# A change to a kernel

A Trainium2 kernel in raw Bass. Each change is traced through the code before it is run; then its result is given, and at the end why.

## The inputs

From the reference program:

~~~python
kernel_name = 'mk_prb_d1_jaxref_r8_603534'
_drawn_inputs = setup_inputs
def setup_inputs(seed: int=0):
    np.random.seed(seed)
    _w = jnp.asarray
    def _L0_attn_setup():
        import jax, jax.numpy as jnp
        import numpy as np
        N_HEAD = 16
        MIN_CTX = 32
        FULL_CTX = 128
        def _pruning_ratio(T):
            if T < MIN_CTX:
                return 1.0
            if T >= FULL_CTX:
                return 0.2
            progress = (T - MIN_CTX) / (FULL_CTX - MIN_CTX)
            return 0.5 - 0.3 * progress
        key = jax.random.key(seed)
        ks = jax.random.split(key, 3)
        B, T, C = (2, 256, 128)
        x = jax.random.normal(ks[0], (B, T, C), jnp.float32)
        w_attn = jax.random.normal(ks[1], (3 * C, C), jnp.float32) * 0.02
        b_attn = jnp.zeros((3 * C,), jnp.float32)
        w_proj = jax.random.normal(ks[2], (C, C), jnp.float32) * 0.02
        b_proj = jnp.zeros((C,), jnp.float32)
        return {'x': x, 'w_attn': w_attn, 'b_attn': b_attn, 'w_proj': w_proj, 'b_proj': b_proj}
    _L0_attn_in = _L0_attn_setup()
    def _L0_ffn_setup():
        import jax, jax.numpy as jnp
        import numpy as np
        B, S, D_MODEL, D_FF, E, R, TOP_K = (4, 256, 128, 512, 8, 16, 2)
        key = jax.random.key(seed)
        ks = jax.random.split(key, 9)
        sd = 1.0 / np.sqrt(D_MODEL)
        return {'hidden_states': jax.random.normal(ks[0], (B, S, D_MODEL), jnp.float32), 'wi': jax.random.normal(ks[1], (D_FF, D_MODEL), jnp.float32) * sd, 'bi': jax.random.normal(ks[2], (D_FF,), jnp.float32) * 0.01, 'wo': jax.random.normal(ks[3], (D_MODEL, D_FF), jnp.float32) * (1.0 / np.sqrt(D_FF)), 'bo': jax.random.normal(ks[4], (D_MODEL,), jnp.float32) * 0.01, 'lora_A': jax.random.normal(ks[5], (E, R, D_MODEL), jnp.float32) * sd, 'lora_B': jax.random.normal(ks[6], (E, D_FF, R), jnp.float32) * 0.02, 'gate_w': jax.random.normal(ks[7], (E, D_MODEL), jnp.float32) * sd, 'gate_b': jax.random.normal(ks[8], (E,), jnp.float32) * 0.01}
    _L0_ffn_in = _L0_ffn_setup()
    _d = {'L0_attn_x': _L0_attn_in['x'], 'L0_attn_w_attn': _L0_attn_in['w_attn'], 'L0_attn_b_attn': _L0_attn_in['b_attn'], 'L0_attn_w_proj': _L0_attn_in['w_proj'], 'L0_attn_b_proj': _L0_attn_in['b_proj'], 'L0_ffn_wi': _L0_ffn_in['wi'], 'L0_ffn_bi': _L0_ffn_in['bi'], 'L0_ffn_wo': _L0_ffn_in['wo'], 'L0_ffn_bo': _L0_ffn_in['bo'], 'L0_ffn_lora_A': _L0_ffn_in['lora_A'], 'L0_ffn_lora_B': _L0_ffn_in['lora_B'], 'L0_ffn_gate_w': _L0_ffn_in['gate_w'], 'L0_ffn_gate_b': _L0_ffn_in['gate_b']}
    _x0 = _d['L0_attn_x']
    _d['L0_attn_x'] = jax.random.normal(jax.random.fold_in(jax.random.key(seed), 1), (8, 512, 128), dtype=_x0.dtype)
    del _x0
    return _d
def setup_inputs(seed=0):
    import zlib
    import numpy as np
    out = dict(_drawn_inputs(seed))
    spreads = {'L0_attn_b_attn': (0.0, 0.531), 'L0_attn_b_proj': (0.0, 0.1)}
    factors = {'L0_attn_w_attn': 8.0,
     'L0_attn_w_proj': 3.586,
     'L0_ffn_bi': 8.0,
     'L0_ffn_bo': 6.371,
     'L0_ffn_gate_b': 23.412}
    for name, (base, spread) in spreads.items():
        noise = np.random.default_rng([zlib.crc32(name.encode()), seed]).standard_normal(out[name].shape)
        drawn = base * np.exp(spread * noise) if base else spread * noise
        out[name] = jnp.asarray(drawn.astype(out[name].dtype))
    for name, factor in factors.items():
        out[name] = (out[name] * factor).astype(out[name].dtype)
    return out
~~~

## The kernel

This version passes the check below. Parts that the changes do not touch are left out, as marked.

~~~python
from contextlib import ExitStack
import concourse.bass as bass
from concourse import mybir
F32 = mybir.dt.float32
BF16 = mybir.dt.bfloat16
ALU = mybir.AluOpType
ACT = mybir.ActivationFunctionType
AX = mybir.AxisListType.X
P = 128
B, T, C = 8, 512, 128
STEPS = 4
NH, HD = 16, 8
NA = T // P
FF, NE, R = 512, 8, 16
NF = FF // P
KEEP = max(1, int(T * 0.2)) - 1
SCALE = 1.0 / HD ** 0.5
EPS = 1e-5
BIG = 1.0e30
MARK = -3.0e38
FAST = 2
SLACK = 8 * FAST
HALVINGS = 8
REACH = 1.25
AIM = KEEP - SLACK / 2 + 0.5
PADS = SLACK
ROUNDS = -(-KEEP // 8)
WIDE = PADS + T
VW = HD + 1
Q_PART = (0, 0, 1, 1, 0, 2)
K_PART = (0, 1, 0, 1, 2, 0)
STACK = 8 * len(Q_PART)
ROWS = 96
UNITS = [(a, h, 4 // w) for a, w in ((0, 1), (1, 2), (2, 4), (3, 4)) for h in range(0, NH, 4 // w)]
NU = len(UNITS)
LAST = [max(u for u in range(NU) if UNITS[u][0] == a) for a in range(NA)]
HEADS_TO = [sum(x[2] for x in UNITS[:u + 1]) for u in range(NU)]
OFF = [P * a * (a + 1) // 2 for a in range(NA + 1)]
FOFF = [sum(T - P * x for x in range(c)) for c in range(NA + 1)]
NS_RING, NT_RING, NM_RING = 3, 2, 2
NA_RING, NP_RING = 6, 4
LAG_T, LAG_P = 3, 6
TAIL = 12
HIDDEN_AT = (14, 18, 22, 26)
FFN_JOBS = [("z", 1, "act"), ("mask0", 2, "dve"), ("mask1", 3, "dve")] + \
    [(f"h{f}{j}", HIDDEN_AT[f] + j, "act") for f in range(NF) for j in range(2)] + \
    [("down", 31, "dve")]
ATT_JOBS = [(f"yt{a}", LAST[a] + LAG_P + 2, "act") for a in range(NA)] + \
    [("proj0", 39, "dve"), ("proj1", LAST[3] + LAG_P + 4, "dve")]
EARLY_JOBS = [("xt", 2, "act"), ("q", 3, "act"), ("k", 4, "act"), ("gate", 8, "dve")]
LATE_JOBS = [(f"s{c}", c, "dve") for c in range(NA)] + [("v", 4, "dve")] + \
    [(f"f{a}", 5 + a, "dve") for a in range(NA)] + [("flag", 31, "dve")]
AHEAD = 10
SEARCH_AT = 9
MARK_AT = SEARCH_AT + 2 * HALVINGS
def early_at(n):
    return NU * n - AHEAD if n else 0
def late_at(n):
    return NU * n + 5 if n else 11
SETUP_JOBS = ["w_attn", "w_in", "w_out", "lora_b", "small", "rows"]
class Plan:
    def __init__(self, steps, preps, setup):
        jobs = [(-1, (name, 0), "act") for name in SETUP_JOBS] if setup else []
        for k in range(steps):
            jobs += [(NU * k + o, (name, k), who) for name, o, who in FFN_JOBS + ATT_JOBS]
        for n in range(preps):
            jobs += [(early_at(n) + o, (name, n), who) for name, o, who in EARLY_JOBS]
            jobs += [(late_at(n) + o, (name, n), who) for name, o, who in LATE_JOBS]
        jobs.sort(key=lambda x: x[0])
        self.at, self.number, self.place, self.reads, self.last = {}, {}, {}, {}, []
        counts = {"act": 0, "dve": 0}
        for i, (t, key, who) in enumerate(jobs):
            self.at.setdefault(t, []).append(key)
            self.number[key] = i
            if key[0][0] == "h" and key[0][2] == "1":
                self.place[key] = self.place[key[0][:2] + "0", key[1]]
# ... lines 77 to 82 left out
def build(nc, x, w_attn, b_attn, w_proj, b_proj, wi, bi, wo, bo, lora_a, lora_b, gate_w, gate_b, out):
    ctx = ExitStack()
    with ctx:
        def sb(name, shape, dt=F32):
            return ctx.enter_context(nc.sbuf_tensor(name, shape, dt))
        def sem(name):
            return ctx.enter_context(nc.semaphore(name))
        ident = sb("ident", [P, P])
        ident16 = sb("ident16", [P, P], BF16)
        ones = sb("ones", [P, T])
        later = sb("later", [P, 2, T])
        causal = sb("causal", [P, P])
        minus_half = sb("minus_half", [P, NA])
        rank = sb("rank", [P, NA, NE])
        ar = sb("ar", [P, NA_RING, T])
        raw = ar[:, :, :].rearrange("p n t -> p (n t)")
        raw_attn = raw[:, 0:384].rearrange("p (t c) -> p t c", t=3)
        raw_wi = raw[:, 384:896].rearrange("p (f c) -> p f c", f=NF)
        raw_wo = raw[:, 896:1408]
        raw_b = raw[:, 1408:1920].rearrange("p (f e r) -> p f e r", f=NF, e=NE)
        raw_a = raw[:, 1920:2048]
        raw_wp = raw[:, 2048:2176]
        raw_gate = sb("raw_gate", [NE, C])
        raw_bi = sb("raw_bi", [NF, P])
        raw_bqk = sb("raw_bqk", [2, P])
        bqk_dh = sb("bqk_dh", [2, P])
        bias_row = sb("bias_row", [1, P + NE])
        bp_row = sb("bp_row", [1, C])
        bo_row = sb("bo_row", [1, C])
        bo2_row = sb("bo2_row", [1, C])
        wq = sb("wq", [C, P])
        wk = sb("wk", [C, P])
        wv = sb("wv", [C, P])
        wi_t = sb("wi_t", [C, FF])
        wo_t = sb("wo_t", [P, NF, C])
        b_t = sb("b_t", [NE * R, FF])
        a_t = sb("a_t", [C, NE * R])
        wp_t = sb("wp_t", [P, C])
        gate_t = sb("gate_t", [C, NE])
        bi_col = sb("bi_col", [P, NF])
        bqk_col = sb("bqk_col", [P, 2])
        bias_b = sb("bias_b", [P, P + NE])
        xs = sb("xs", [P, 2, NA, C])
        stats = sb("stats", [P, NA, 6])
        mv = sb("mv", [P, NA, 2])
        var = sb("var", [P, NA])
        rstd = sb("rstd", [P, NA])
        xn = sb("xn", [P, NA, C])
        xnt = sb("xnt", [C, 2, T])
        qk32 = sb("qk32", [P, 2, T])
        parts = sb("parts", [P, 2, 3, T], BF16)
        qs = sb("qs", [ROWS, 2, NH, T], BF16)
        ks = sb("ks", [ROWS, 2, NH, T], BF16)
        va = sb("va", [P, 2, NA, NH * VW])
        s0 = sb("s0", [P, FOFF[NA]])
        ft = sb("ft", [P, FOFF[NA]])
        nf = sb("nf", [P, OFF[NA]])
        work = sb("work", [P, NA, WIDE])
        junk = sb("junk", [P, 2, T], BF16)
        greatest = sb("greatest", [P, NA])
        halves = sb("halves", [P, HALVINGS, NA])
        cut = sb("cut", [P, NA])
        above = sb("above", [P, NA])
        step_to = sb("step_to", [P, NA])
        count = sb("count", [P, NA])
        bad = sb("bad", [P, 2, NA])
        flag = sb("flag", [1, 1])
        flag_i = sb("flag_i", [1, 1], mybir.dt.int32)
        pads01 = sb("pads01", [P, NA, PADS])
        query = sb("query", [P, NA])
        reach = sb("reach", [P, NA])
        all_low = sb("all_low", [P, NA])
        few = sb("few", [P, NA])
        pad_no = sb("pad_no", [P, NA, PADS])
        top8 = sb("top8", [P, NA, 8])
        mask = sb("mask", [P, 2, OFF[NA]])
        logit = sb("logit", [P, NA, NE])
        less = sb("less", [P, NA, NE + 1])
        expd = sb("expd", [P, NA, NE + 1])
        eq = sb("eq", [P, NA, NE])
        tie = sb("tie", [P, NA, NE])
        hot = sb("hot", [P, 2, NA, NE])
        best = sb("best", [P, 4, NA])
        den = sb("den", [P, NA])
        vsum = sb("vsum", [P, 2, NA])
        rest = sb("rest", [P, 2, T])
        hot_x = sb("hot_x", [P, 2, 2, NA, NE * R], BF16)
        z = sb("z", [P, T])
        zm = sb("zm", [P, 2, T])
        h = sb("h", [P, 4, T])
        hsum = sb("hsum", [P, NF, T])
        down = sb("down", [P, NA, C])
        mx = sb("mx", [P, NA_RING, 4])
        pr = sb("pr", [P, NP_RING, T])
        rec = sb("rec", [P, NH])
        y = sb("y", [P, NA, NH, HD])
        yt = sb("yt", [P, NA, P])
        res = sb("res", [P, NA, C])
        def bank(name):
            return ctx.enter_context(nc.psum_tensor(name, [P, 512], F32))
        ps_s = [bank(f"ps_s{i}") for i in range(NS_RING)]
        ps_t = [bank(f"ps_t{i}") for i in range(NT_RING)]
        ps_o = bank("ps_o")
        ps_m = [bank(f"ps_m{i}") for i in range(NM_RING)]
        names = ["w_in", "x_in", "const", "w_prep", "scored", "masked", "shifted", "turned", "weighed",
# ... lines 188 to 205 left out
        def run_block(i, steps, preps, setup=False):
            plan = Plan(steps, preps, setup)
            into = (lambda n: 0) if setup else (lambda n: (n + 1) % 2)
            end = NU * max(steps, preps) + TAIL
            def early(t):
                return [(n, t - early_at(n)) for n in range(preps) if t >= early_at(n)]
            def late(t):
                return [(n, t - late_at(n)) for n in range(preps) if t >= late_at(n)]
            def full(name, k):
                return plan.number[name, k] + 1
            def wait_full(eng, name, k):
                eng.wait_ge(m_full, full(name, k))
            def wait_read(eng, name, k):
                who, n = plan.reads[name, k]
                eng.wait_ge(act_read if who == "act" else dve_read, n)
            def m_bank(name, k):
                return ps_m[plan.place[name, k] % NM_RING]
            with nc.Block() as block:
                def store(sp, k, part):
                    wait_read(sp, ("proj0", "proj1")[part], k)
                    lo, hi = ((0, NA - 1), (NA - 1, NA))[part]
                    b = i * STEPS + k
                    sp.dma_start(out_d[bass.ds(b, 1), :, lo:hi, :].rearrange("o p a c -> p (o a) c"),
                                 res[:, lo:hi, :]).then_inc(stored, 16)
                @block.sync
                def _(sp):
# ... lines 232 to 249 left out
                    def fetch(n):
                        if n >= 1:
                            wait_read(sp, "down", n - 1)
                        b = i * STEPS + (1 + n)
                        if n == STEPS - 1:
                            b = (B - STEPS) - i * (B - STEPS)
                        sp.dma_start(xs[:, into(n), :, :],
                                     x_d[bass.ds(b, 1)].rearrange("o p a c -> p (o a) c")).then_inc(x_in, 16)
                    if not setup:
                        fetch(0)
                    for k in range(max(steps, preps)):
                        if k < preps:
                            for t in range(2):
# ... lines 263 to 268 left out
                                for j in range(len(part)):
                                    sp.dma_start(stack[8 * j:8 * j + 8, into(k), :, :], parts[:, t, part[j], :])\
                                        .then_inc(stacked, 16)
                        if k >= 1 and steps:
# ... lines 273 to 282 left out
                def _(pool):
                    chain = [0]
                    def link(ins):
                        chain[0] += 1
                        ins.then_inc(pool_chain, 1)
                        pool.wait_ge(pool_chain, chain[0])
                    if setup:
# ... lines 290 to 307 left out
                        link(nc.gpsimd.iota(pad_no[:, :, :], pattern=[[0, NA], [1, PADS]], base=0, channel_multiplier=0,
                                            allow_small_or_imprecise_dtypes=True))
                        nc.gpsimd.memset(va[:, :, :, :], 1.0).then_inc(const, 1)
                    def pool_early(n, e):
                        if e == 0:
# ... lines 313 to 326 left out
                    def pool_late(n, e):
# ... lines 328 to 332 left out
                        if MARK_AT + 7 <= e < MARK_AT + 7 + NA:
# ... lines 334 to 338 left out
                            if not setup:
                                pool.wait_ge(masked, NH * NA * n)
                            nc.gpsimd.tensor_tensor(mask[:, into(n), OFF[a]:OFF[a + 1]], nf[:, OFF[a]:OFF[a + 1]],
                                                    work[:, a, PADS:PADS + P * (a + 1)], ALU.add)\
                                .then_inc(mask_done, 1)
                    for t in range(end):
                        k, o = divmod(t, NU)
                        if k < steps:
                            a, h0, g = UNITS[o]
                            w = P * (a + 1)
                            for j in range(g):
                                col = ar[:, t % NA_RING, w * j:w * j + w]
                                pool.wait_ge(masked, NH * NA * k + HEADS_TO[o] - g + j + 1)
                                nc.gpsimd.tensor_scalar(col, col, -1.0, mx[:, t % NA_RING, j:j + 1], ALU.mult, ALU.add)\
                                    .then_inc(shifted, 1)
# ... lines 354 to 366 left out
                def _(act):
                    chain = [0]
                    def link(ins):
                        chain[0] += 1
                        ins.then_inc(act_chain, 1)
                    def copy(dst, src, name, k, last=True, **kw):
                        ins = nc.scalar.activation(dst, src, ACT.Identity, **kw)
                        ins.then_inc(act_read if last else act_chain, 1)
                    if setup:
                        wait_full(act, "w_attn", 0)
                        m = m_bank("w_attn", 0)
                        copy(wq[:, :].rearrange("c (d h) -> c d h", d=HD), m[:, 0:128].rearrange("c (h d) -> c d h", d=HD),
                             "w_attn", 0, False)
                        copy(wk[:, :].rearrange("c (d h) -> c d h", d=HD),
                             m[:, 128:256].rearrange("c (h d) -> c d h", d=HD), "w_attn", 0, False)
                        copy(wv[:, :], m[:, 256:384], "w_attn", 0)
                        wait_full(act, "w_in", 0)
# ... lines 384 to 398 left out
                    def act_early(n, e):
                        if e == 9:
# ... lines 401 to 404 left out
                            for j in range(2):
                                nc.scalar.activation(
                                    hot_x[:, into(n), j].rearrange("p a (e r) -> p (a e) r", r=R),
                                    hot[:, j].rearrange("p a (e o) -> p (a e) o", o=1).to_broadcast([P, NA * NE, R]),
                                    ACT.Identity).then_inc(hot_wide, 1)
# ... lines 410 to 413 left out
                    def act_late(n, e):
                        if SEARCH_AT <= e < MARK_AT and (e - SEARCH_AT) % 2 == 0:
                            r = (e - SEARCH_AT) // 2
                            act.wait_ge(halved, (HALVINGS + 1) * n + r + 1)
                            if r == 0:
                                act.wait_ge(nf_done, NA * (n + 1))
                            for a in (2, 3):
                                nc.scalar.activation(junk[:, a - 2, 0:P * (a + 1)], nf[:, OFF[a]:OFF[a + 1]], ACT.Sign,
                                                     bias=cut[:, a:a + 1], scale=-1.0, accum_out=above[:, a:a + 1])\
                                    .then_inc(counted, 1)
                    for t in range(end):
                        k, o = divmod(t, NU)
                        for name, n in plan.at.get(t, []):
                            if plan.reads[name, n][0] != "act":
                                continue
                            wait_full(act, name, n)
                            m = m_bank(name, n)
                            if name == "xt":
                                if n >= 1 and not setup:
                                    wait_full(act, f"h{NF - 1}1", n - 1)
                                copy(xnt[:, into(n), :], m[:, :], name, n)
                            elif name in ("q", "k"):
                                j = ("q", "k").index(name)
# ... lines 437 to 461 left out
                        if 0 <= u < NU * steps:
                            a, h0, g = UNITS[u % NU]
                            act.wait_ge(turned, u + 1)
                            if u >= NP_RING:
                                act.wait_ge(summed, u - NP_RING + 1)
                            w = P * (a + 1) * g
                            nc.scalar.activation(pr[:, u % NP_RING, 0:w], ps_t[u % NT_RING][:, 0:w], ACT.Exp, scale=-1.0)\
                                .then_inc(weighed, 1)
                        for n, e in early(t):
                            act_early(n, e)
                        for n, e in late(t):
                            act_late(n, e)
                @block.tensor
                def _(pe):
                    def fill(name, n):
# ... lines 477 to 479 left out
                        m = m_bank(name, n)
                        c = into(n)
                        if name == "w_attn":
                            pe.wait_ge(w_in, 16 * 16)
                            pe.wait_ge(const, 1)
                            for j in range(3):
                                last = nc.tensor.transpose(m[:, P * j:P * j + P], raw_attn[:, j, :], ident[:, :])
                        elif name == "w_in":
                            for f in range(NF):
                                last = nc.tensor.transpose(m[:, P * f:P * f + P], raw_wi[:, f, :], ident[:, :])
                        elif name == "w_out":
                            for f in range(NF):
                                last = nc.tensor.transpose(m[:, P * f:P * f + P], raw_wo[:, P * f:P * f + P], ident[:, :])
                        elif name == "lora_b":
                            for f in range(NF):
                                last = nc.tensor.transpose(m[:, P * f:P * f + P],
                                                           raw_b[:, f].rearrange("p e r -> p (e r)"), ident[:, :])
                        elif name == "small":
                            nc.tensor.transpose(m[:, 0:P], raw_a, ident[:, :])
                            nc.tensor.transpose(m[:, P:2 * P], raw_wp, ident[:, :])
                            nc.tensor.transpose(m[:, 256:264], raw_gate[:, :], ident[0:NE, 0:NE])
                            nc.tensor.transpose(m[:, 264:268], raw_bi[:, :], ident[0:NF, 0:NF])
                            pe.wait_ge(w_prep, 3)
                            last = nc.tensor.transpose(m[:, 268:270], bqk_dh[:, :], ident[0:2, 0:2])
                        elif name == "rows":
                            last = nc.tensor.matmul(m[:, 0:P + NE], ones[0:1, 0:P], bias_row[:, :], start=True, stop=True)
                        elif name == "xt":
                            pe.wait_ge(xn_done, NA * (n + 1))
                            for a in range(NA):
                                last = nc.tensor.transpose(m[:, P * a:P * a + P], xn[:, a, :], ident[:, :])
                        elif name in ("q", "k"):
                            wait_read(pe, "xt", n)
                            last = nc.tensor.matmul(m[:, :], (wq if name == "q" else wk)[:, :], xnt[:, c, :],
                                                    start=True, stop=True)
                        elif name == "v":
                            for a in range(NA):
                                last = nc.tensor.matmul(m[:, P * a:P * a + P], xnt[:, c, P * a:P * a + P], wv[:, :],
                                                        start=True, stop=True)
                        elif name == "gate":
                            if setup:
                                wait_read(pe, "small", 0)
                            for a in range(NA):
                                last = nc.tensor.matmul(m[:, NE * a:NE * a + NE], xnt[:, c, P * a:P * a + P], gate_t[:, :],
                                                        start=True, stop=True)
                        elif name[0] == "s":
                            j = int(name[1])
                            pe.wait_ge(stacked, 192 * (n + 1))
                            last = nc.tensor.matmul(m[:, 0:T - P * j], ks[:, c, 0, P * j:P * j + P], qs[:, c, 0, P * j:T],
                                                    start=True, stop=True)
                        elif name == "flag":
                            pe.wait_ge(sel, n + 1)
                            last = nc.tensor.matmul(m[0:1, 0:NA], ones[:, 0:1], bad[:, 0, :], start=True, stop=True)
                        elif name[0] == "f":
                            a = int(name[1])
                            pe.wait_ge(scanned, NA * (n + 1))
                            for j in range(a + 1):
                                at = FOFF[j] + P * (a - j)
                                last = nc.tensor.transpose(m[:, P * j:P * j + P], ft[:, at:at + P], ident[:, :])
                        elif name == "z":
                            last = nc.tensor.matmul(m[:, :], a_t[:, :], xnt[:, n % 2, :], start=True, stop=True)
                        elif name[0:4] == "mask":
                            j = int(name[4])
                            for a in range(NA):
                                last = nc.tensor.matmul(m[:, P * a:P * a + P], hot_x[:, n % 2, j, a, :], ident16[:, :],
                                                        start=True, stop=True)
                        elif name[0] == "h":
                            f, j = int(name[1]), int(name[2])
                            wait_read(pe, f"mask{j}", n)
                            if j == 0:
                                nc.tensor.matmul(m[:, :], wi_t[:, P * f:P * f + P], xnt[:, n % 2, :], start=True, stop=False)
                            else:
                                wait_read(pe, f"h{f}0", n)
                            last = nc.tensor.matmul(m[:, :], b_t[:, P * f:P * f + P], zm[:, j, :], start=False, stop=True,
                                                    skip_group_check=(j == 1))
                        elif name == "down":
                            pe.wait_ge(h_sum, NF * (n + 1))
                            for a in range(NA):
                                for f in range(NF):
                                    nc.tensor.matmul(m[:, P * a:P * a + P], hsum[:, f, P * a:P * a + P], wo_t[:, f, :],
                                                     start=(f == 0), stop=False)
                                last = nc.tensor.matmul(m[:, P * a:P * a + P], ones[0:1, 0:P], bo2_row[:, :],
                                                        start=False, stop=True)
                        elif name[0:2] == "yt":
                            a = int(name[2])
                            pe.wait_ge(normed, NA * n + a + 1)
                            last = nc.tensor.transpose(m[:, 0:P], y[:, a, :, :].rearrange("p h d -> p (h d)"), ident[:, :])
                        elif name[0:4] == "proj":
                            lo, hi = ((0, NA - 1), (NA - 1, NA))[int(name[4])]
                            wait_read(pe, f"yt{hi - 1}", n)
                            for a in range(lo, hi):
                                at = P * (a - lo)
                                nc.tensor.matmul(m[:, at:at + P], yt[:, a, :], wp_t[:, :], start=True, stop=False)
                                last = nc.tensor.matmul(m[:, at:at + P], ones[0:1, 0:P], bp_row[:, :],
                                                        start=False, stop=True)
                        last.then_inc(m_full, 1)
                    def score(u):
                        k, o = divmod(u, NU)
                        a, h0, g = UNITS[o]
                        w = P * (a + 1)
                        if o == 0 and k >= 1:
                            pe.wait_ge(stacked, 192 * k)
                        if u >= NS_RING:
                            kk, oo = divmod(u - NS_RING, NU)
                            pe.wait_ge(masked, NH * NA * kk + HEADS_TO[oo])
                        for j in range(g):
                            last = nc.tensor.matmul(ps_s[u % NS_RING][:, w * j:w * j + w], qs[:, k % 2, h0 + j, P * a:P * a + P],
                                                    ks[:, k % 2, h0 + j, 0:w], start=True, stop=True)
                        last.then_inc(scored, 1)
                    def turn(u):
                        k, o = divmod(u, NU)
                        a, h0, g = UNITS[o]
                        pe.wait_ge(shifted, NH * NA * k + HEADS_TO[o])
                        if u >= NT_RING:
                            pe.wait_ge(weighed, u - NT_RING + 1)
                        for j in range(g * (a + 1)):
                            last = nc.tensor.transpose(ps_t[u % NT_RING][:, P * j:P * j + P],
                                                       ar[:, u % NA_RING, P * j:P * j + P], ident[:, :])
                        last.then_inc(turned, 1)
                    def weigh(u):
                        k, o = divmod(u, NU)
                        a, h0, g = UNITS[o]
                        pe.wait_ge(weighed, u + 1)
                        if h0 == 0 and NA * k + a >= 1:
                            pe.wait_ge(normed, NA * k + a)
                        for j in range(g):
                            hh = h0 + j
                            for c in range(a + 1):
                                at = P * ((a + 1) * j + c)
                                last = nc.tensor.matmul(ps_o[:, VW * hh:VW * hh + VW], pr[:, u % NP_RING, at:at + P],
                                                        va[:, k % 2, c, VW * hh:VW * hh + VW], start=(c == 0), stop=(c == a))
                        last.then_inc(summed, 1)
                    if setup:
                        for name in SETUP_JOBS:
                            fill(name, 0)
                    for t in range(end):
                        for name, n in plan.at.get(t, []):
                            fill(name, n)
                        if t < NU * steps:
                            score(t)
                        if 0 <= t - LAG_T < NU * steps:
                            turn(t - LAG_T)
                        if 0 <= t - LAG_P < NU * steps:
                            weigh(t - LAG_P)
                @block.vector
                def _(dve):
                    chain = [0]
                    def link(ins):
                        chain[0] += 1
                        ins.then_inc(dve_chain, 1)
                        dve.wait_ge(dve_chain, chain[0])
                    if setup:
                        for stack in (qs, ks):
                            nc.vector.memset(stack[:, 0].rearrange("p h t -> p (h t)").bitcast(F32), 0.0)\
                                .then_inc(zeroed, 1)
                        nc.vector.memset(ones[:, :], 1.0).then_inc(w_prep, 1)
                        for e in range(NE):
                            link(nc.vector.memset(rank[:, :, e:e + 1], float(NE - e)))
                        dve.wait_ge(w_in, 16 * 16)
                        nc.vector.tensor_copy(bqk_dh[:, :].rearrange("t (d h) -> t d h", d=HD),
                                              raw_bqk[:, :].rearrange("t (h d) -> t d h", d=HD)).then_inc(w_prep, 1)
                        nc.vector.tensor_scalar(bo2_row[:, :], bo_row[:, :], 2.0, None, ALU.mult).then_inc(w_prep, 1)
                    def constants():
                        for stack in (qs, ks):
                            nc.vector.memset(stack[:, 1].rearrange("p h t -> p (h t)").bitcast(F32), 0.0)\
                                .then_inc(zeroed, 1)
                        dve.wait_ge(const, 2)
                        link(nc.vector.reciprocal(reach[:, :], query[:, :]))
                        link(nc.vector.tensor_scalar(reach[:, :], reach[:, :], REACH * KEEP, 1.0, ALU.mult, ALU.min))
                        link(nc.vector.tensor_scalar(all_low[:, :], query[:, :], KEEP + 0.5, None, ALU.is_lt))
                        for a in range(NA):
                            w = P * (a + 1)
                            link(nc.vector.memset(few[:, a:a + 1], float(w - AIM if a < 2 else w - 2 * AIM)))
                    def moments(n):
                        c = into(n)
                        dve.wait_ge(x_in, 16 * (n + 1))
                        for a in range(NA):
# ... lines 656 to 664 left out
                    def normalise(n):
                        dve.wait_ge(rooted, n + 1)
                        if n >= 1:
                            wait_full(dve, "xt", n - 1)
                        for a in range(NA):
                            nc.vector.tensor_scalar(xn[:, a, :], xs[:, into(n), a, :], mv[:, a, 0:1], rstd[:, a:a + 1],
                                                    ALU.subtract, ALU.mult).then_inc(xn_done, 1)
                    def wide(col):
                        return col.rearrange("p (a o) -> p a o", o=1).to_broadcast([P, NA, NE])
                    def choose(j):
                        link(nc.vector.tensor_reduce(best[:, j, :], logit[:, :, :], AX, ALU.max))
                        link(nc.vector.tensor_tensor(eq[:, :, :], logit[:, :, :], wide(best[:, j, :]), ALU.is_equal))
                        link(nc.vector.tensor_tensor(tie[:, :, :], eq[:, :, :], rank[:, :, :], ALU.mult))
                        link(nc.vector.tensor_reduce(best[:, 2 + j, :], tie[:, :, :], AX, ALU.max))
                        ins = nc.vector.tensor_tensor(hot[:, j], tie[:, :, :], wide(best[:, 2 + j, :]), ALU.is_equal)
                        return ins
# ... lines 681 to 700 left out
                    def share(n):
                        dve.wait_ge(exp_done, n + 1)
                        link(nc.vector.tensor_reduce(den[:, :], expd[:, :, 0:NE], AX, ALU.add))
                        link(nc.vector.reciprocal(den[:, :], den[:, :]))
                        c = into(n)
                        link(nc.vector.tensor_scalar(vsum[:, c, :], expd[:, :, NE:NE + 1].rearrange("p a o -> p (a o)"),
                                                     1.0, None, ALU.add))
                        link(nc.vector.tensor_tensor(vsum[:, c, :], vsum[:, c, :], den[:, :], ALU.mult))
# ... lines 709 to 724 left out
                    def search_start(n):
                        dve.wait_ge(dve_read, plan.reads[f"f{NA - 1}", n][1])
                        link(nc.vector.tensor_tensor(step_to[:, :], greatest[:, :], reach[:, :], ALU.mult))
                        for r in range(HALVINGS):
                            link(nc.vector.tensor_scalar(halves[:, r, :], step_to[:, :], 0.5 ** (r + 1), None, ALU.mult))
                        nc.vector.tensor_copy(cut[:, :], halves[:, 0, :]).then_inc(halved, 1)
                    def search_count(n, r):
                        dve.wait_ge(halved, (HALVINGS + 1) * n + r + 1)
                        if r == 0:
                            dve.wait_ge(nf_done, NA * (n + 1))
                            if n >= 1:
                                dve.wait_ge(mask_done, NA * n)
                        for a in (0, 1):
                            w = P * (a + 1)
                            chain[0] += 1
                            nc.vector.tensor_scalar(work[:, a, PADS:PADS + w], nf[:, OFF[a]:OFF[a + 1]], cut[:, a:a + 1],
                                                    None, ALU.is_lt, ALU.add, accum_out=above[:, a:a + 1])\
                                .then_inc(dve_chain, 1)
                    def search_step(n, r):
                        dve.wait_ge(dve_chain, chain[0])
                        dve.wait_ge(counted, 2 * HALVINGS * n + 2 * (r + 1))
                        link(nc.vector.tensor_tensor(step_to[:, :], above[:, :], few[:, :], ALU.is_ge))
                        link(nc.vector.scalar_tensor_tensor(out=step_to[:, :], in0=step_to[:, :], scalar=-0.5,
                                                            in1=halves[:, r, :], op0=ALU.add, op1=ALU.mult))
                        nc.vector.tensor_tensor(cut[:, :], cut[:, :], step_to[:, :], ALU.add).then_inc(halved, 1)
                    def under_threshold(n):
                        dve.wait_ge(halved, (HALVINGS + 1) * (n + 1))
                        link(nc.vector.scalar_tensor_tensor(out=cut[:, :], in0=all_low[:, :], scalar=-BIG / 10,
                                                            in1=cut[:, :], op0=ALU.mult, op1=ALU.add))
                        for a in range(NA):
                            chain[0] += 1
                            nc.vector.tensor_scalar(work[:, a, PADS:PADS + P * (a + 1)], nf[:, OFF[a]:OFF[a + 1]],
                                                    cut[:, a:a + 1], None, ALU.is_ge, ALU.add,
                                                    accum_out=count[:, a:a + 1]).then_inc(dve_chain, 1)
                    def in_reach():
                        dve.wait_ge(dve_chain, chain[0])
                        link(nc.vector.tensor_scalar(bad[:, 0, :], count[:, :], KEEP + 0.5, None, ALU.is_gt))
                        link(nc.vector.scalar_tensor_tensor(out=bad[:, 1, :], in0=all_low[:, :], scalar=1000.0,
                                                            in1=count[:, :], op0=ALU.mult, op1=ALU.add))
                        link(nc.vector.tensor_scalar(bad[:, 1, :], bad[:, 1, :], KEEP - SLACK - 0.5, None, ALU.is_lt))
                        nc.vector.tensor_tensor(bad[:, 0, :], bad[:, 0, :], bad[:, 1, :], ALU.add).then_inc(sel, 1)
                        link(nc.vector.tensor_scalar(count[:, :], count[:, :], SLACK - KEEP, None, ALU.add))
                        link(nc.vector.tensor_tensor(pads01[:, :, :], pad_no[:, :, :],
                                                     count[:, :].rearrange("p (a o) -> p a o", o=1)
                                                     .to_broadcast([P, NA, PADS]), ALU.is_lt))
                        link(nc.vector.tensor_scalar(work[:, :, 0:PADS], pads01[:, :, :], 3.1e38, MARK, ALU.mult, ALU.add))
                    def marks():
                        for a in range(NA):
                            chain[0] += 1
                            data = work[:, a, PADS:PADS + P * (a + 1)]
                            nc.vector.scalar_tensor_tensor(out=data, in0=data, scalar=MARK, in1=nf[:, OFF[a]:OFF[a + 1]],
                                                           op0=ALU.mult, op1=ALU.add).then_inc(dve_chain, 1)
                        dve.wait_ge(dve_chain, chain[0])
                    def one_round():
                        for a in range(NA):
                            chain[0] += 1
                            nc.vector.max(top8[:, a, :], work[:, a, 0:PADS + P * (a + 1)]).then_inc(dve_chain, 1)
                        for a in range(NA):
                            dve.wait_ge(dve_chain, chain[0] - (NA - 1) + a)
                            row = work[:, a, 0:PADS + P * (a + 1)]
                            nc.vector.match_replace(row, top8[:, a, :], row, MARK).then_inc(dve_chain, 1)
                        chain[0] += NA
                        dve.wait_ge(dve_chain, chain[0])
                    def rounds_from_scratch(n):
                        wait_full(dve, "flag", n)
                        nc.vector.tensor_reduce(flag[:, :], m_bank("flag", n)[0:1, 0:NA], AX, ALU.add).then_inc(dve_read, 1)
                        dve.wait_ge(dve_read, plan.reads["flag", n][1])
                        link(nc.vector.tensor_copy(flag_i[:, :], flag[:, :]))
                        failed = dve.value_load(flag_i[0:1, 0:1])
                        with dve.If(failed > 0):
                            dve.sem_clear(again)
                            nc.vector.memset(work[:, :, 0:PADS], MARK).then_inc(again, 1)
                            dve.wait_ge(again, 1)
                            nc.vector.memset(work[:, :, 0:8 * ROUNDS - KEEP], 1.0e37).then_inc(again, 1)
                            for a in range(NA):
                                nc.vector.tensor_copy(work[:, a, PADS:PADS + P * (a + 1)], nf[:, OFF[a]:OFF[a + 1]])\
                                    .then_inc(again, 1)
                            dve.wait_ge(again, 2 + NA)
                            with dve.Fori(0, ROUNDS):
                                dve.sem_clear(again)
                                for a in range(NA):
                                    nc.vector.max(top8[:, a, :], work[:, a, 0:PADS + P * (a + 1)]).then_inc(again, 1)
                                for a in range(NA):
                                    dve.wait_ge(again, a + 1)
                                    row = work[:, a, 0:PADS + P * (a + 1)]
                                    nc.vector.match_replace(row, top8[:, a, :], row, MARK).then_inc(again, 1)
                                dve.wait_ge(again, 2 * NA)
                    def penalties():
                        for a in range(NA):
                            data = work[:, a, PADS:PADS + P * (a + 1)]
                            nc.vector.tensor_scalar(data, data, MARK / 2, -BIG, ALU.is_gt, ALU.mult).then_inc(selected, 1)
                    for t in range(end):
                        k, o = divmod(t, NU)
                        for name, n in plan.at.get(t, []):
                            if plan.reads[name, n][0] != "dve":
                                continue
                            m = m_bank(name, n)
                            if name == "v":
                                wait_full(dve, name, n)
                                if setup:
                                    wait_read(dve, "rows", 0)
                                    dve.wait_ge(const, 2)
                                elif n >= 1:
                                    dve.wait_ge(summed, NU * n)
                                for a in range(NA):
                                    ins = nc.vector.tensor_tensor(
                                        va[:, into(n), a, :].rearrange("p (h d) -> p h d", d=VW)[:, :, 0:HD],
                                        m[:, P * a:P * a + P].rearrange("p (h d) -> p h d", d=HD),
                                        bias_b[:, 0:P].rearrange("p (h d) -> p h d", d=HD), ALU.add)
                                ins.then_inc(dve_read, 1)
                            elif name == "gate":
                                route(n)
                            elif name[0] == "s":
                                forget(n, int(name[1]))
                            elif name == "flag":
                                rounds_from_scratch(n)
                            elif name[0] == "f":
                                a = int(name[1])
                                wait_full(dve, name, n)
                                if n >= 1 and a == 0:
                                    dve.wait_ge(mask_done, NA * n)
                                nc.vector.tensor_scalar(nf[:, OFF[a]:OFF[a + 1]], m[:, 0:P * (a + 1)], -1.0, None,
                                                        ALU.mult, ALU.min, accum_out=greatest[:, a:a + 1])\
                                    .then_inc(dve_read, 1)
                            elif name[0:4] == "mask":
                                j = int(name[4])
                                wait_full(dve, name, n)
                                wait_read(dve, "z", n)
                                if n >= 1:
                                    wait_full(dve, f"h{NF - 1}1", n - 1)
                                nc.vector.tensor_tensor(zm[:, j, :], m[:, :], z[:, :], ALU.mult).then_inc(dve_read, 1)
                            elif name == "down":
                                wait_full(dve, name, n)
                                for a in range(NA):
                                    ins = nc.vector.scalar_tensor_tensor(
                                        out=down[:, a, :], in0=m[:, P * a:P * a + P], scalar=vsum[:, n % 2, a:a + 1],
                                        in1=xs[:, n % 2, a, :], op0=ALU.mult, op1=ALU.add)
                                ins.then_inc(dve_read, 1)
                            elif name[0:4] == "proj":
                                lo, hi = ((0, NA - 1), (NA - 1, NA))[int(name[4])]
                                wait_full(dve, name, n)
                                wait_read(dve, "down", n)
                                if n >= 1:
                                    dve.wait_ge(stored, 32 * n)
                                nc.vector.tensor_tensor(res[:, lo:hi, :].rearrange("p a c -> p (a c)"),
                                                        m[:, 0:P * (hi - lo)],
                                                        down[:, lo:hi, :].rearrange("p a c -> p (a c)"), ALU.add)\
                                    .then_inc(dve_read, 1)
                        if k < steps:
                            a, h0, g = UNITS[o]
                            w = P * (a + 1)
                            dve.wait_ge(scored, t + 1)
                            if t >= NA_RING:
                                dve.wait_ge(turned, t - NA_RING + 1)
                            if h0 == 0 and k >= 1:
                                dve.wait_ge(mask_done, NA * (k - 1) + a + 1)
                            for j in range(g):
                                nc.vector.tensor_tensor_reduce(
                                    out=ar[:, t % NA_RING, w * j:w * j + w], in0=ps_s[t % NS_RING][:, w * j:w * j + w],
                                    in1=mask[:, k % 2, OFF[a]:OFF[a + 1]], scale=1.0, scalar=MARK, op0=ALU.add, op1=ALU.max,
                                    accum_out=mx[:, t % NA_RING, j:j + 1]).then_inc(masked, 1)
                        for kk in range(steps):
                            for a in range(NA):
                                if t == NU * kk + LAST[a] + LAG_P:
                                    dve.wait_ge(summed, NU * kk + LAST[a] + 1)
                                    if kk >= 1:
                                        wait_full(dve, f"yt{a}", kk - 1)
                                    o3 = ps_o[:, 0:NH * VW].rearrange("p (h d) -> p h d", d=VW)
                                    link(nc.vector.reciprocal(rec[:, :].rearrange("p (h o) -> p h o", o=1),
                                                              o3[:, :, HD:VW]))
                                    nc.vector.tensor_tensor(
                                        y[:, a, :, :], o3[:, :, 0:HD],
                                        rec[:, :].rearrange("p (h o) -> p h o", o=1).to_broadcast([P, NH, HD]), ALU.mult)\
                                        .then_inc(normed, 1)
                        for n, e in early(t):
                            if e == 0:
                                moments(n)
                                if setup:
                                    constants()
                            if e == 1:
                                normalise(n)
                            if e == 10:
                                share(n)
                        for n, e in late(t):
                            if e == SEARCH_AT - 1:
                                search_start(n)
                            if SEARCH_AT <= e < MARK_AT:
                                (search_step if (e - SEARCH_AT) % 2 else search_count)(n, (e - SEARCH_AT) // 2)
                            if e == MARK_AT:
                                under_threshold(n)
                            if e == MARK_AT + 1:
                                in_reach()
                            if e == MARK_AT + 2:
                                marks()
                            if MARK_AT + 3 <= e < MARK_AT + 3 + FAST:
                                one_round()
                            if e == 32:
                                penalties()
            with nc.Block() as clear:
                @clear.sync
                def _(sp):
                    for one in s.values():
                        sp.sem_clear(one)
        run_block(0, 0, 1, setup=True)
        with nc.Fori(0, B // STEPS) as i:
            run_block(i, STEPS, STEPS)
_INS = ['L0_attn_x', 'L0_attn_w_attn', 'L0_attn_b_attn', 'L0_attn_w_proj', 'L0_attn_b_proj', 'L0_ffn_wi', 'L0_ffn_bi',
        'L0_ffn_wo', 'L0_ffn_bo', 'L0_ffn_lora_A', 'L0_ffn_lora_B', 'L0_ffn_gate_w', 'L0_ffn_gate_b']
def kernel(**inputs):
    import numpy as _np
    import concourse.bacc as _bacc
    from concourse import mybir as _mybir
    from concourse.bass_utils import run_bass_kernel_spmd as _run
    nc = _bacc.Bacc("TRN2", target_bir_lowering=False, num_devices=1)
    arrays, args = {}, []
    for name in _INS:
        a = _np.ascontiguousarray(inputs[name])
        arrays[f"in_{name}"] = a
        args.append(nc.dram_tensor(f"in_{name}", a.shape, _mybir.dt.from_np(a.dtype), kind="ExternalInput").ap())
    out = nc.dram_tensor("out", (8, 512, 128), _mybir.dt.float32, kind="ExternalOutput").ap()
# ... lines 945 to 948 left out
~~~

## The check

Each version is built for the chip and then run in the instruction-level simulator with its race detector on. The run must end, and the outputs must be finite and agree with the reference within bounds. A version can fail by a data race, a semaphore race, a deadlock, NaN or inf, wrong values, a read of memory that it has not written, or a refusal by the build. The simulator fills memory that was never written with NaN and refuses most reads of bytes that still belong to an earlier tile. The race detector takes semaphore waits and drains, with what follows from them, as order. Queue order serves between TensorE's matmuls and transposes, except in the row-tile case below; on another engine it does not order a compute instruction's write after an earlier compute instruction's read, whatever the distance. It also counts as data races, when nothing orders them, two engines on one PSUM bank and 32-partition quadrant, reads included; two matmuls from different row tiles of one tiling mode into one bank and quadrant; and two Pool instructions in which different Q7 cores both read or both write the same 16 partitions, the cores being counted from each operand's start partition. A wait on an engine's compute instruction covers its earlier compute instructions. Most reads of SBUF or PSUM bytes last written under another tensor's name are refused, padding included.

## Change 1, to the kernel above

~~~diff
--- before.py
+++ after.py
@@ -27,6 +27,7 @@
 ROUNDS = -(-KEEP // 8)
 WIDE = PADS + T
 VW = HD + 1
+OW = 512 // NH
 Q_PART = (0, 0, 1, 1, 0, 2)
 K_PART = (0, 1, 0, 1, 2, 0)
 STACK = 8 * len(Q_PART)
@@ -133,7 +134,7 @@
         parts = sb("parts", [P, 2, 3, T], BF16)
         qs = sb("qs", [ROWS, 2, NH, T], BF16)
         ks = sb("ks", [ROWS, 2, NH, T], BF16)
-        va = sb("va", [P, 2, NA, NH * VW])
+        va = sb("va", [P, 2, NA, (NH - 1) * VW + OW])
         s0 = sb("s0", [P, FOFF[NA]])
         ft = sb("ft", [P, FOFF[NA]])
         nf = sb("nf", [P, OFF[NA]])
@@ -605,8 +606,8 @@
                             hh = h0 + j
                             for c in range(a + 1):
                                 at = P * ((a + 1) * j + c)
-                                last = nc.tensor.matmul(ps_o[:, VW * hh:VW * hh + VW], pr[:, u % NP_RING, at:at + P],
-                                                        va[:, k % 2, c, VW * hh:VW * hh + VW], start=(c == 0), stop=(c == a))
+                                last = nc.tensor.matmul(ps_o[:, OW * hh:OW * hh + OW], pr[:, u % NP_RING, at:at + P],
+                                                        va[:, k % 2, c, VW * hh:VW * hh + OW], start=(c == 0), stop=(c == a))
                         last.then_inc(summed, 1)
                     if setup:
                         for name in SETUP_JOBS:
@@ -828,7 +829,7 @@
                                     dve.wait_ge(summed, NU * n)
                                 for a in range(NA):
                                     ins = nc.vector.tensor_tensor(
-                                        va[:, into(n), a, :].rearrange("p (h d) -> p h d", d=VW)[:, :, 0:HD],
+                                        va[:, into(n), a, 0:NH * VW].rearrange("p (h d) -> p h d", d=VW)[:, :, 0:HD],
                                         m[:, P * a:P * a + P].rearrange("p (h d) -> p h d", d=HD),
                                         bias_b[:, 0:P].rearrange("p (h d) -> p h d", d=HD), ALU.add)
                                 ins.then_inc(dve_read, 1)
@@ -889,7 +890,7 @@
                                     dve.wait_ge(summed, NU * kk + LAST[a] + 1)
                                     if kk >= 1:
                                         wait_full(dve, f"yt{a}", kk - 1)
-                                    o3 = ps_o[:, 0:NH * VW].rearrange("p (h d) -> p h d", d=VW)
+                                    o3 = ps_o[:, :].rearrange("p (h d) -> p h d", d=OW)
                                     link(nc.vector.reciprocal(rec[:, :].rearrange("p (h o) -> p h o", o=1),
                                                               o3[:, :, HD:VW]))
                                     nc.vector.tensor_tensor(
~~~

### Trace

1. Diff, in order.
 - `OW = 512 // NH` is a new constant, 32.
 - `va` goes from `NH * VW` = 144 to `(NH - 1) * VW + OW` = 135 + 32 = 167 columns per slot. This touches SBUF space and the strides of `va`.
 - `weigh`: the output slice of `ps_o` becomes 32 columns at 32·hh. The moving operand becomes 32 columns of `va` at 9·hh.
 - Job `v` on the vector queue: the destination is cut to `0:NH * VW` before the rearrange.
 - Normalisation: `o3` views all 512 columns of `ps_o` with d = 32.

2. Do the slices stay in bounds? Output: hh = 0 gives 0:32, hh = 7 gives 224:256, hh = 15 gives 480:512. `ps_o` is `[P, 512]` F32, one 2 KiB bank, so the last slice ends at the edge. Moving operand: hh = 0 gives 0:32, hh = 7 gives 63:95, hh = 15 gives 135:167. The width is 167, so the last slice ends exactly there. `va[:, into(n), a, 0:NH * VW]` has 144 = 16·9 columns and 512 = 16·32, so both rearranges divide.

3. Does each output column hold what the reader takes? Column 32·hh + d is the weighted sum of `va` column 9·hh + d. For d = 0..7 that is head hh's value column, and for d = 8 it is the ones column 9·hh + 8, which job `v` skips through `[:, :, 0:HD]`. The reader takes `o3[:, :, HD:VW]`, that is 32·hh + 8, for the reciprocal and `o3[:, :, 0:HD]` for the values. Columns d = 9..31 hold other heads' products and are never read. Head 3: columns 96..103 and 104, from `va` 27..34 and 35. The mapping agrees.

4. Who writes `va` columns 144..166, newly read by hh = 13, 14 and 15 (hh = 13 reads 117:149)? `nc.gpsimd.memset(va[:, :, :, :], 1.0).then_inc(const, 1)` covers the whole widened tensor, both slots, all four chunks. These bytes are finite and written under the name `va`. In setup, job `v` does `dve.wait_ge(const, 2)` before its write, so the vector work follows the fill; the tail travels by the same order as the ones columns, which also come only from that fill.

5. Could a wider read race with job `v`? The old reads over all heads already covered columns 0..143 of the same slot and chunk; the question is whether head 0's read of columns 9..31 is earlier than their write. Job `v` writes every head and every chunk in one group ending in one `dve_read`. For step k = 1 the slot is 1, written by prep n = 0 at t = 5 + 4 = 9; `weigh(44)` is at t = 50. Its chain is `masked` from the vector queue after t = 9, then `shifted`, `turned`, `weighed`. A wait on an engine's compute instruction covers its earlier compute instructions, so all chunks have landed. Step 0 reads slot 0, filled in the setup block or by n = 3 (into = 0) in the previous trip.

6. Could job `v` overwrite a slot still being read? At n = 2 it writes slot 1, last read by step 1. `dve.wait_ge(summed, NU * n)` waits for 88, both steps 0 and 1 complete. At n = 1 it waits for 44, step 0, whose slot 0 it overwrites. At n = 0 it writes slot 1, read by step 3 of the previous trip, before that block's end. Closed.

7. Accumulation bits: `start=(c == 0)` clears the whole bank's bits, as the Trainium skill's PSUM page states, but not the data. Heads run c = 0..a in turn, each closed before the next opens. With a = 3, head 0 makes four matmuls, then head 1 clears the bits; head 0's data stay. Disjoint 32-column outputs keep this sound.

8. `ps_o` between engines: the first unit of row block a waits `normed` ≥ NA·k + a, so the vector read of block a − 1 is over. The vector read waits `summed` ≥ NU·kk + LAST[a] + 1. The next block's first weigh cannot enter the bank before `normed`. Wider output changes no bank or quadrant.

9. Space: `va` grows 2·4·23·4 = 736 bytes, from 4608 to 5344. The printed tensors sum: through `parts` 53928; `qs`, `ks` 65536 gives 119464; old `va` 124072; through `work` 147880; through `mask` 161120; through `hot_x` 170352; through `hsum` 192880; through `pr` 203216; end 209424. New total 210160. The Trainium skill's SBUF page gives about 208 KiB usable. The margin is about 2,700 bytes; rounding the small tensors to 32 bytes costs about 340. It fits. PSUM is unchanged.

10. Operand rules: F32 moving data of 32 columns, 4-byte aligned start 36·hh, output one bank, vector reads one PSUM tensor. All legal.

11. Nothing found fails. The riskiest new access is hh = 15 reading `va` up to column 167, closed by the full-tensor memset and the new width. The forecast is that the check passes.

Verdict before the run: it passes the check (chance of passing: 93 in 100).

### Result

The version passed the check.

## Why change 1 passed

A near version read memory that it had not written, or went out of bounds:

~~~text
RuntimeError: Attempt to read data for psum tensor ps_o (id: 6) accessed memory that's partially uninitialized
~~~

From that version to this one:

~~~diff
--- before.py
+++ after.py
@@ -607,6 +607,6 @@
                             for c in range(a + 1):
                                 at = P * ((a + 1) * j + c)
-                                last = nc.tensor.matmul(ps_o[:, VW * hh:VW * hh + VW], pr[:, u % NP_RING, at:at + P],
-                                                        va[:, k % 2, c, VW * hh:VW * hh + VW], start=(c == 0), stop=(c == a))
+                                last = nc.tensor.matmul(ps_o[:, OW * hh:OW * hh + OW], pr[:, u % NP_RING, at:at + P],
+                                                        va[:, k % 2, c, VW * hh:VW * hh + OW], start=(c == 0), stop=(c == a))
                         last.then_inc(summed, 1)
                     if setup:
~~~

The riskiest point is the agreement between the columns that `weigh` writes in `ps_o` and the columns that the normalisation reads. The reader views `ps_o[:, :]` with `d=OW`, so head hh is read at 32·hh to 32·hh + 8. The line that keeps this right is the output slice `ps_o[:, OW * hh:OW * hh + OW]`: it writes 32·hh to 32·hh + 31 for each head, and all 512 columns over sixteen heads.

The near version differs only in that matmul. It still writes `VW * hh:VW * hh + VW`, columns 0 to 143, under the same strided reader. The reciprocal then needs columns 8, 40, 72, 104 and 136, which are written, and 168 to 488, which are not. That fits "partially uninitialized" on `ps_o`. The message does not name the instruction; the reciprocal is the likely one, since it reads first.

The wider moving slice ends at 135 + 32 = 167, the new width of `va`, and `nc.gpsimd.memset(va[:, :, :, :], 1.0)` writes its tail.

The deciding rule, that a read of unwritten PSUM is refused, comes from the check and the message; the column mapping comes from the code.

On a chip. No chip run of this version is shown, and a pass in the simulator leaves that open.

The trace in hindsight. Steps 2 and 3 decided it: slices in bounds and reader columns matching written columns.

Step 3 is false in "hold other heads' products": for head 15, columns d = 9..31 come from `va` 144..166, the ones tail, as step 4 implies. Nothing reads them.

Step 5 is false in "at t = 5 + 4 = 9": `late_at(0)` is 11, so job `v` comes at t = 15. Unit 44 is masked at t = 44, still later, so the order holds.

The other counts recount correctly, 210160 bytes included. Step 4 rests partly on left-out lines for the other increment of `const`, and step 9 on no further tensor standing in the lines left out. The pass settles both doubts for the simulator and the build.

To carry over. When a change restrides a PSUM tile's reader, list the columns each matmul writes and the columns each view reads, and check that every read column is written first. Where the matmul's moving slice widens too, check its last slice against the tensor's width and its fill.
